# A change to a kernel

A Trainium2 kernel in raw Bass. Each change is traced through the code before it is run; then its result is given, and at the end why.

## The inputs

The reference program's inputs, by name, type and shape:

~~~text
x: float32 [6250, 256]
src: int32 [200000]
dst: int32 [200000]
edge_attr_128: float32 [200000, 128]
node_vec1: float32 [6250, 1]
node_vec1_n2: float32 [6250, 1]
L0_gnn_z_in: float32 [512, 256]
L0_gnn_z_out: float32 [512, 256]
L0_gnn_W_cent: float32 [1, 256]
L0_gnn_b_cent: float32 [256]
L0_gnn_W_vor: float32 [1, 256]
L0_gnn_b_vor: float32 [256]
L0_gnn_W_sum: float32 [128, 256]
L0_gnn_b_sum: float32 [256]
L0_ffn_router_w: float32 [8, 256]
L0_ffn_w1: float32 [8, 256, 256]
L0_ffn_b1: float32 [8, 256]
L0_ffn_w2: float32 [8, 256, 256]
L0_ffn_b2: float32 [8, 256]
L1_gnn_Wq: float32 [256, 256]
L1_gnn_bq: float32 [256]
L1_gnn_Wk: float32 [256, 256]
L1_gnn_bk: float32 [256]
L1_gnn_Wv: float32 [256, 256]
L1_gnn_bv: float32 [256]
L1_gnn_Wo: float32 [256, 256]
L1_gnn_bo: float32 [256]
L1_ffn_Wr: float32 [256, 8]
L1_ffn_br: float32 [8]
L1_ffn_W1: float32 [8, 256, 512]
L1_ffn_b1: float32 [8, 512]
L1_ffn_W2: float32 [8, 512, 256]
L1_ffn_b2: float32 [8, 256]
L1_ffn_gamma: float32 [256]
L1_ffn_beta: float32 [256]
~~~

## The kernel

This version passes the check below. Parts that the changes do not touch are left out, as marked.

~~~python
from contextlib import ExitStack
import concourse.bass as bass
from concourse import mybir
F32 = mybir.dt.float32
BF16 = mybir.dt.bfloat16
I32 = mybir.dt.int32
U32 = mybir.dt.uint32
ALU = mybir.AluOpType
ACT = mybir.ActivationFunctionType
AX = mybir.AxisListType
P = 128
N = 6250
E = 200000
D = 256
FE = 128
NB = -(-N // P)
LASTP = N - (NB - 1) * P
CB = 7
# ... lines 19 to 24 left out
SW = HEADS * HW + HEADS
# ... lines 26 to 38 left out
GB = 8
NP1 = 3
# ... lines 41 to 49 left out
RING_OH = 10
# ... lines 51 to 59 left out
RB = 4
# ... lines 61 to 70 left out
        self.eng, self.sem, self.n = eng, sem, 0
# ... lines 72 to 76 left out
    def then(self, ins):
        self.add(ins)
        self.wait()
# ... lines 80 to 84 left out
def allocate(nc, ctx):
# ... lines 86 to 88 left out
    m.sem = lambda name: ctx.enter_context(nc.semaphore(name))
# ... lines 90 to 105 left out
    m.zidx = sb("zidx", [P, 2, NB], I32)
# ... lines 107 to 112 left out
    m.big = sb("big", [P, 47552])
    return m
def cut(region, at, *dims, dt=None):
    size = 1
    for d in dims:
        size *= d
    words = size // 2 if dt == BF16 else size
    v = region[:, at:at + words]
    assert at + words <= region.shape[1], (at, words, region.shape)
    if dt is not None:
        v = v.bitcast(dt)
    names = "abcd"[:len(dims)]
    if len(dims) > 1:
        v = v.rearrange(f"p ({' '.join(names)}) -> p {' '.join(names)}", **{n: d for n, d in zip(names, dims)})
    return v, at + words
class SortPlan:
    def __init__(self, bufs, bits, places, before=None):
# ... lines 130 to 150 left out
def sort_vector(dve, v, plan, flip, half, s_step, s_turn, s_half, copies):
# ... lines 152 to 186 left out
    for j in range(7):
# ... lines 188 to 190 left out
        assert n == plan.flipped(j)
# ... lines 192 to 212 left out
        assert n == plan.turned(j)
# ... lines 214 to 231 left out
    assert n == plan.final
# ... lines 233 to 264 left out
def layout_first(m):
    z = Mem()
    at = 0
    z.x, at = cut(m.big, at, KC)
    z.y, at = cut(m.big, at, KC)
    z.half, at = cut(m.big, at, 1024)
    z.src, at = cut(m.big, at, EC, dt=I32)
    z.dst, at = cut(m.big, at, EC, dt=I32)
    z.eid, at = cut(m.big, at, EC, dt=I32)
    z.t1, at = cut(m.big, at, LM + 1, dt=I32)
    z.idx1, at = cut(m.big, at, L1, dt=I32)
    z.goes1, at = cut(m.big, at, L1)
    z.last1, at = cut(m.big, at, NP1, 3)
    z.prev1, at = cut(m.big, at, 1, dt=I32)
    z.pint, at = cut(m.big, at, 1, dt=I32)
    z.bits, at = cut(m.big, at, 8, dt=I32)
    z.rows, at = cut(m.big, at, RING1, GB, FE)
    z.zeros, at = cut(m.big, at, 1024)
    z.iota_jt, at = cut(m.big, at, P, GB, dt=BF16)
    z.zb, at = cut(m.big, at, P, dt=BF16)
    z.nlo, at = cut(m.big, at, EC, dt=BF16)
    z.nhi, at = cut(m.big, at, EC, dt=BF16)
    z.onehots = []
    for r in range(RING_OH - 2):
        q, at = onehot_layout(m, at)
        z.onehots.append(q)
    for half in (KC // 2, KC + KC // 2):
        q, end = onehot_layout(m, half)
        assert end <= half + KC // 2
        z.onehots.append(q)
    z.saved, at = cut(m.big, at, NP1 - 1, FE)
    z.hist, at = cut(m.big, at, NP1 + 1, P)
    z.cum, at = cut(m.big, at, NP1 + 1, P)
    z.nrow, at = cut(m.big, at, P)
    z.nrow_i, at = cut(m.big, at, P, dt=I32)
    z.ends, at = cut(m.big, at, NP1 + 1)
    z.offs, at = cut(m.big, at, NP1 + 1)
    z.table, at = cut(m.big, at, NP1 + 1, P, dt=I32)
    z.trash, at = cut(m.big, at, 2, P, dt=I32)
    z.node, at = cut(m.big, at, NB)
    z.turned, at = cut(m.big, at, 2 * NP1 + 3, 64)
    z.tmp, at = cut(m.big, at, 2, NB)
    z.padk, at = cut(m.big, at, NB, dt=I32)
    z.t2, at = cut(m.big, at, L2 + 1, dt=I32)
    z.prev2, at = cut(m.big, at, 1, dt=I32)
    z.rown, at = cut(m.big, at, RP)
    z.rowi, at = cut(m.big, at, RP, dt=I32)
    z.tails = []
    for _part in range(NP1):
        q, at = tail_layout(m, at, FE)
        z.tails.append(q)
    assert at <= m.big.shape[1] - NODE_WORDS
# ... lines 317 to 319 left out
    q.lo, at = cut(m.big, at, P, GB, dt=BF16)
    q.hi, at = cut(m.big, at, HI, GB, dt=BF16)
    return q, at
def make_keys(v, st, z, part):
    xi, yi = z.x.bitcast(I32), z.y.bitcast(I32)
    of = slice(EDGE_CUT[part], EDGE_CUT[part + 1])
# ... lines 326 to 330 left out
    at, n = PART_START[part], PART_COLS[part]
# ... lines 332 to 341 left out
def load_places(q, t, z, part, s_loaded):
    at, n = PART_KEYS[part], PART_COLS[part]
    q.dma_start(z.t1[:, 0:n + 1], bass.AP(tensor=t["keys1"].tensor, offset=at, ap=[[n, P], [1, n + 1]])).then_inc(s_loaded, 16)
    q.dma_start(z.prev1[1:P, :], bass.AP(tensor=t["keys1"].tensor, offset=at + n - 1, ap=[[n, P - 1], [1, 1]]),
# ... lines 346 to 352 left out
    sem = m.sem
# ... lines 354 to 432 left out
    q.cont, at = cut(m.big, at, 1)
    q.same, at = cut(m.big, at, 1)
    q.rep, at = cut(m.big, at, 1)
    q.look, at = cut(m.big, at, 1, dt=I32)
    q.row_i, at = cut(m.big, at, 1, dt=I32)
    q.row_f, at = cut(m.big, at, 1)
    q.to, at = cut(m.big, at, 1)
    q.to_i, at = cut(m.big, at, 1, dt=I32)
    q.eq, at = cut(m.big, at, P)
    q.main, at = cut(m.big, at, width)
    return q, at
def tail_groups(dve, v, st, q, last, bank, s_need, s_turned, s_look, done=0):
# ... lines 445 to 448 left out
    st.then(v.scalar_tensor_tensor(out=q.rep, in0=q.same, scalar=0.5, in1=q.cont, op0=ALU.is_lt, op1=ALU.mult))
# ... lines 450 to 459 left out
def attribute_sums(nc, m, t, w, z, f):
    sem, bank = m.sem, m.bank
    (_early, *later), plan = sort_plans(z, m.bank)
    s_g = [sem(f"attributes_gathered{r}") for r in range(RING1)]
    s_st = [sem(f"sums_stored{r}") for r in range(RING1)]
    s_scan, s_dve = sem("sum_steps"), sem("shadow_steps")
    s_oh, s_ohfree, s_hist = sem("count_onehots_ready"), sem("count_onehots_free"), sem("counts_ready")
    s_pre, s_offs, s_turn5 = sem("prefix_ends"), sem("prefix_offsets"), sem("prefix_turned")
    s_tab, s_tabst = sem("tables_ready"), sem("tables_stored")
    s_step, s_turn, s_half = m.sort_sems
    s_key, s_keys, s_t2 = sem("keys2_ready"), sem("keys2_stored"), sem("keys2_loaded")
    s_zero, s_trash = sem("query_rows_zeroed"), sem("spare_rows_zeroed")
    s_copied = sem("sums_copied")
    s_lkey, s_lkeys, s_lt1, s_late = sem("late_keys_ready"), sem("late_keys_stored"), sem("late_keys_loaded"), sem("late_places_ready")
    s_need, s_turned, s_look = sem("tail_nodes_ready"), sem("tail_nodes_turned"), sem("tail_look_ready")
    s_found, s_eq, s_prod = sem("tail_rows_found"), sem("tail_groups_ready"), sem("tail_products")
    s_main, s_fix, s_fixed = sem("tail_rows_loaded"), sem("tail_rows_ready"), sem("tail_rows_stored")
    HB, GH = EC // GB, GB // 2
    with nc.Block() as block:
        @block.gpsimd
        def _(pool):
            for b in range(B1):
                r = b % RING1
                if b * GB in PART_START[1:]:
                    pool.wait_ge(s_late, PART_START.index(b * GB))
                if b >= RING1:
                    pool.wait_ge(s_st[r], 16 * (b // RING1))
                    pool.wait_ge(s_scan, GB * (b - RING1 + 1))
                for k in range(GB):
                    c = b * GB + k
                    pool.indirect_dma_start(out=z.rows[:, r, k, :], out_offset=None, in_=w["edge_attr_128"][:, :],
                                            in_offset=bass.IndirectOffsetOnAxis(ap=z.idx1[:, c:c + 1], axis=0)
                                            ).then_inc(s_g[r], 16)
            pool.wait_ge(s_tabst, 32 * (NP1 + 1))
            for h, q in enumerate(z.tails):
# ... lines 495 to 500 stand in the diff
            pool.wait_ge(s_trash, 32)
# ... lines 502 to 511 stand in the diff
            sp.dma_start(t["sums"][PLACES:SUMROWS, :].rearrange("(p k) f -> p (k f)", p=43), z.zeros[0:43, 0:3 * FE]).then_inc(s_trash, 16)
            sp.dma_start(t["st"][ROWS:STROWS, :].rearrange("(p k) f -> p (k f)", p=43), z.zeros[0:43, 0:3 * SW]).then_inc(s_trash, 16)
            load_node_inputs(sp, f, w)
            for h in range(1, NP1):
                sp.wait_ge(s_lkey, h)
                store_keys(sp, t, later[h - 1], h, s_lkeys)
                sp.wait_ge(s_lkeys, 16 * h)
                load_places(sp, t, z, h, s_lt1)
            sp.wait_ge(s_tab, 1)
            for k, table in enumerate((*t["lastpos"], t["lastrow"])):
                sp.dma_start(table[0:SPARE, :].rearrange("(b p) o -> b (p o)", p=P), z.table[0:NB, k]).then_inc(s_tabst, 16)
                sp.dma_start(table[SPARE:SPARE + P, :].rearrange("(b p) o -> b (p o)", p=P), z.trash[0:1, k // NP1]).then_inc(s_tabst, 16)
            sp.wait_ge(s_key, 1)
            sp.dma_start(t["keys2"].rearrange("(p k) -> p k", p=P), plan.buf(plan.final).bitcast(I32)).then_inc(s_keys, 16)
            sp.wait_ge(s_keys, 16)
            sp.dma_start(z.t2, bass.AP(tensor=t["keys2"].tensor, offset=0, ap=[[L2, P], [1, L2 + 1]])).then_inc(s_t2, 16)
            sp.dma_start(z.prev2[1:P, :], bass.AP(tensor=t["keys2"].tensor, offset=L2 - 1, ap=[[L2, P - 1], [1, 1]]),
                         allow_slow_non_contiguous=True).then_inc(s_t2, 16)
            sp.wait_ge(s_tabst, 32 * (NP1 + 1))
            sp.wait_ge(s_trash, 32)
        def count(dve, v, u):
            k, b = u // HB, u % HB
            r, col = u % RING_OH, slice(b * GB, (b + 1) * GB)
            if u >= RING_OH:
                dve.wait_ge(s_ohfree, u - RING_OH + 1)
            v.tensor_tensor(z.onehots[r].lo, z.iota_jt, z.nlo[:, col].unsqueeze(1).to_broadcast([P, P, GB]), ALU.is_equal)
            v.tensor_tensor(z.onehots[r].hi, z.iota_jt[:, 0:HI, :], z.nhi[:, col].unsqueeze(1).to_broadcast([P, HI, GB]),
                            ALU.is_equal).then_inc(s_oh, 1)
        def shadow(dve, v, st):
            def codes(index):
                for lo in range(0, EC, 800):
                    part = slice(lo, lo + 800)
# ... lines 544 to 551 left out
            for h in range(1, NP1):
# ... lines 553 to 558 left out
                for n, cost in enumerate(sort_vector(dve, v, late, m.flip, z.half, s_step, s_turn, s_half, True)):
# ... lines 560 to 604 left out
            st.then(v.tensor_scalar(z.table[0:64], z.cum[0:64], -1.0, 0.0, ALU.add, ALU.max))
            for k in range(1, NP1):
                ins = v.tensor_scalar(z.table[0:64, k], z.table[0:64, k], float(P * PART_START[k]), None, ALU.add)
# ... lines 608 to 612 left out
            ind, cumr, rows = (z.turned[:, k, 0:NB] for k in (NP1, 2 * NP1 + 1, 2 * NP1 + 2))
# ... lines 614 to 625 left out
            st.add(v.tensor_scalar(m.zidx[:, 0, :], ind, float(DEG), None, ALU.min))
            st.add(v.tensor_scalar(m.zidx[:, 1, :], deg, float(DEG), None, ALU.min))
            st.add(v.scalar_tensor_tensor(out=pad, in0=rows, scalar=float(S), in1=deg, op0=ALU.mult, op1=ALU.subtract))
            st.then(v.tensor_tensor(cumr, cumr, rows, ALU.subtract))
            yield 2.5
            st.then(v.scalar_tensor_tensor(out=gap, in0=z.node, scalar=float(ROWS), in1=cumr, op0=ALU.add, op1=ALU.subtract))
            st.then(v.scalar_tensor_tensor(out=rows, in0=rows, scalar=0.5, in1=gap, op0=ALU.is_lt, op1=ALU.mult))
            st.then(v.tensor_tensor(m.firstrow[:, :], cumr, rows, ALU.add))
# ... lines 634 to 638 left out
            for lo in range(0, EC, 800):
                part = slice(lo, lo + 800)
# ... lines 641 to 651 left out
            for n, cost in enumerate(sort_vector(dve, v, plan, m.flip, z.half, s_step, s_turn, s_half, True)):
# ... lines 653 to 656 left out
            v.memset(z.prev2, 0).then_inc(s_key, 1)
# ... lines 658 to 677 left out
            for h, q in enumerate(z.tails):
# ... lines 679 to 682 left out
        def _(dve):
# ... lines 684 to 699 left out
            for b in range(B1):
                r = b % RING1
                dve.wait_ge(s_g[r], 16 * GB * (b // RING1 + 1))
                for k in range(GB):
# ... lines 704 to 709 left out
                    if c in PART_START:
                        scan.then(v.tensor_copy(own, z.rows[:, r, k, :]))
                        continue
                    scan.then(v.scalar_tensor_tensor(out=own, in0=sum_of((k - 1) % GB), scalar=z.goes1[:, c:c + 1],
                                                     in1=z.rows[:, r, k, :], op0=ALU.mult, op1=ALU.add))
# ... lines 715 to 722 left out
            for h, q in enumerate(z.tails):
                v.tensor_tensor(q.main, q.main, bank[7][:, h * P:(h + 1) * P], ALU.add).then_inc(s_fix, 1)
        @block.tensor
        def _(pe):
# ... lines 727 to 751 left out
                tr = pe.transpose(bank[6][0:64, (1 + k) * P:(2 + k) * P], z.turned[:, k], m.ident[:, :])
            tr.then_inc(s_offs, 1)
            pe.wait_ge(s_pre, 2)
            pe.matmul(bank[6][0:64, 0:NP1 + 1], lhsT=m.above[0:64, 0:64], rhs=z.ends[0:64, :], start=True, stop=True,
                      skip_group_check=True).then_inc(s_offs, 1)
            pe.wait_ge(s_pre, 3)
            for k, x in enumerate((*(z.cum[0:64, i] for i in range(NP1 + 1)), z.nrow[0:64, :])):
                tr = pe.transpose(bank[7][:, k * 64:(k + 1) * 64], x, m.ident[0:64, 0:64])
            tr.then_inc(s_turn5, 1)
            sort_tensor(pe, m, plan, s_step, s_turn)
            for h, q in enumerate(z.tails):
                pe.wait_ge(s_need, h + 1)
                pe.transpose(bank[6][:, 0:P], q.eq, m.ident[:, :]).then_inc(s_turned, 1)
            pe.wait_ge(s_eq, 1)
            pe.wait_ge(s_copied, 2 * B1)
            ends = (*(z.saved[:, h] for h in range(NP1 - 1)), z.rows[:, (B1 - 1) % RING1, GB - 1, :])
            for h, q in enumerate(z.tails):
                mm = pe.matmul(bank[7][:, h * P:(h + 1) * P], lhsT=q.eq, rhs=ends[h], start=True, stop=True, skip_group_check=True)
            mm.then_inc(s_prod, 1)
        @block.scalar
        def _(act):
            into = [t["sums"][P * at:P * (at + n), :].rearrange("(p k) f -> p k f", p=P) for at, n in zip(PART_START, PART_COLS)]
            qz = t["qrow"][0:ROWS, :].rearrange("(p k) d -> p (k d)", p=P)
            for b in range(B1):
                r = b % RING1
                part = sum(b * GB >= at for at in PART_START) - 1
                c = b * GB - PART_START[part]
                for k in range(2):
                    act.wait_ge(s_scan, min(GB * b + GH * (k + 1) + 1, GB * B1))
                    nc.scalar.activation(z.rows[:, r, GH * k:GH * (k + 1), :].rearrange("p k f -> p (k f)"), m.bank[2 + k][:, :],
                                         ACT.Copy).then_inc(s_copied, 1)
                act.wait_ge(s_copied, 2 * b + 2)
                act.dma_start(into[part][:, c:c + GB, :], z.rows[:, r]).then_inc(s_st[r], 16)
# ... lines 785 to 790 stand in the diff
    for b in range(CB):
        st.add(v.bn_stats(stats[:, b, :], x[:, b, :]))
    st.wait()
    st.add(v.tensor_copy(rstd[:, 0, 0:1], stats[:, 0, 0:1]))
    for b in range(CB):
        ins = v.bn_aggr(mv[:, b, :], stats[:, b, :])
    ins.then_inc(act_sem, 1)
    dve.wait_ge(back_sem, want_back)
    st.then(v.reciprocal(rstd[:, 1, :], rstd[:, 0, :]))
    for b in range(CB):
        st.add(v.tensor_scalar(out[:, b, :], x[:, b, :], mv[:, b, 0:1], rstd[:, 1, b:b + 1], ALU.subtract, ALU.mult))
    st.wait()
class Banks:
    def __init__(self, banks):
        self.banks, self.n = banks, 0
    def next(self):
        self.n += 1
        return self.banks[(self.n - 1) % len(self.banks)]
def node_inputs(m):
    f = Mem()
    at = m.big.shape[1] - NODE_WORDS
    f.w1, at = cut(m.big, at, 2, NE, D)
    f.w2, at = cut(m.big, at, 2, NE, D)
    f.wqkv, at = cut(m.big, at, 2, 3, D)
    f.wsum, at = cut(m.big, at, D)
    f.b1, at = cut(m.big, at, 2 * NE)
    f.router, at = cut(m.big, at, 2, NE)
    f.rowc, at = cut(m.big, at, 6, D)
    f.bkv, at = cut(m.big, at, 2 * D)
# ... lines 820 to 825 stand in the diff
NODE_WORDS = 2 * 2 * NE * D + 6 * D + D + 4 * NE + 6 * D + 3 * D + 2 * NB + CB * D
def load_node_inputs(act, f, w):
    for k in range(2):
        put(act.dma_start(f.w1[:, k], w["L0_ffn_w1"].rearrange("e (k p) f -> p k e f", p=P)[:, k]), f.loaded)
        put(act.dma_start(f.w2[:, k], w["L0_ffn_w2"].rearrange("e (k p) f -> p k e f", p=P)[:, k]), f.loaded)
    loads = [
        (f.wqkv[:, :, 0], w["L1_gnn_Wq"].rearrange("(k p) f -> p k f", p=P)),
        (f.wqkv[:, :, 1], w["L1_gnn_Wk"].rearrange("(k p) f -> p k f", p=P)),
        (f.wqkv[:, :, 2], w["L1_gnn_Wv"].rearrange("(k p) f -> p k f", p=P)),
        (f.wsum, w["L0_gnn_W_sum"]),
        (f.rowc[:, 0], w["L0_gnn_W_cent"].to_broadcast([P, D])),
        (f.rowc[:, 1], w["L0_gnn_b_cent"].unsqueeze(0).to_broadcast([P, D])),
        (f.rowc[:, 2], w["L0_gnn_W_vor"].to_broadcast([P, D])),
        (f.rowc[:, 3], w["L0_gnn_b_vor"].unsqueeze(0).to_broadcast([P, D])),
        (f.rowc[:, 4], w["L0_gnn_b_sum"].unsqueeze(0).to_broadcast([P, D])),
        (f.rowc[:, 5], w["L1_gnn_bq"].unsqueeze(0).to_broadcast([P, D])),
        (f.bkv[:, 0:D], w["L1_gnn_bk"].unsqueeze(0).to_broadcast([P, D])),
        (f.bkv[:, D:2 * D], w["L1_gnn_bv"].unsqueeze(0).to_broadcast([P, D])),
        (f.b2[0:NE, :], w["L0_ffn_b2"]),
    ]
    for dst, src in loads:
        put(act.dma_start(dst, src), f.loaded)
    for e in range(NE):
        put(act.dma_start(f.b1[:, 2 * e:2 * e + 2], w["L0_ffn_b1"][e, :].rearrange("(k p) -> p k", p=P),
                          allow_slow_non_contiguous=True), f.loaded)
    for k in range(2):
        put(act.dma_start(f.router[:, k, :], w["L0_ffn_router_w"][:, k * P:(k + 1) * P].rearrange("e p -> p e"),
                          allow_slow_non_contiguous=True), f.loaded)
    for k, name in enumerate(("node_vec1_n2", "node_vec1")):
        put(act.dma_start(f.nodes[:, k, 0:NB - 1], w[name][0:(NB - 1) * P, :].rearrange("(b p) o -> p (b o)", p=P),
                          allow_slow_non_contiguous=True), f.loaded)
        put(act.dma_start(f.nodes[0:LASTP, k, NB - 1:NB], w[name][(NB - 1) * P:N, :]), f.loaded)
    put(act.dma_start(f.x0, w["x"][0:CN, :].rearrange("(b p) d -> p b d", p=P)), f.s_x[0])
def node_stage(nc, m, t, w, f):
    sem = m.sem
    w1, w2, wqkv, wsum, b1, router = f.w1, f.w2, f.wqkv, f.wsum, f.b1, f.router
    rowc, bkv, b2, nodes = f.rowc, f.bkv, f.b2, f.nodes
    late_x, at = cut(m.big, 0, 2, CB, D)
# ... lines 864 to 871 stand in the diff
    qo, at = cut(m.big, at, CB, D)
    emb, at = cut(m.big, at, CB, D)
    tT, at = cut(m.big, at, 2, 2, CN)
    tTb, at = cut(m.big, at, 2, CN)
    hT, at = cut(m.big, at, 2, 2, CN)
    combT, at = cut(m.big, at, CN)
    bn, at = cut(m.big, at, 3, CB, 6)
    mv, at = cut(m.big, at, 3, CB, 2)
    rstd, at = cut(m.big, at, 3, 2, CB)
    lg, at = cut(m.big, at, CB, NE)
    top, at = cut(m.big, at, CB, NE)
    topi, at = cut(m.big, at, CB, NE, dt=U32)
    topf, at = cut(m.big, at, CB, NE)
    wts, at = cut(m.big, at, 3, CB)
    comb, at = cut(m.big, at, 2, CB, NE)
    comb2, at = cut(m.big, at, CB, NE)
    eps, at = cut(m.big, at, 2)
    assert at <= m.big.shape[1] - NODE_WORDS
# ... lines 890 to 896 stand in the diff
    s_x2 = [sem(f"x2_stored{r}") for r in range(3)]
    s_stats = [sem(f"norm_stats{k}") for k in range(3)]
    s_dev = [sem(f"norm_deviation{k}") for k in range(3)]
    s_af, s_ar = s["banks_for_scalar_filled"], s["banks_for_scalar_read"]
    s_vf, s_vr = s["banks_for_vector_filled"], s["banks_for_vector_read"]
    LOADS = 16 * (4 + 13 + NE + 2 + 4)
    RA = RV = 4
    def pairs(j):
        return range(2 * j, min(2 * j + 2, CB))
    with nc.Block() as block:
        @block.sync
        def _(sp):
            def load_x(c):
                r = c % 3
                if c >= 3:
                    sp.wait_ge(s["late_tokens_ready"], c - 2)
                    sp.wait_ge(s_x2[r], 16 * (c // 3))
                if c == NC - 1:
                    put(sp.dma_start(xs[r][:, 0:CB - 1], w["x"][c * CN:c * CN + (CB - 1) * P, :].rearrange(
                        "(b p) d -> p b d", p=P)), s_x[r])
                    put(sp.dma_start(xs[r][0:LASTP, CB - 1], w["x"][N - LASTP:N, :]), s_x[r])
                else:
                    put(sp.dma_start(xs[r], w["x"][c * CN:(c + 1) * CN, :].rearrange("(b p) d -> p b d", p=P)), s_x[r])
            load_x(1)
            load_x(2)
            for c in range(NC):
                sp.wait_ge(s_stats[2], c + 1)
                put(sp.dma_start(t["x2"][c * CN:(c + 1) * CN, :].rearrange("(b p) d -> p b d", p=P), xs[c % 3]), s_x2[c % 3])
                if c + 3 < NC:
                    load_x(c + 3)
                sp.wait_ge(s["kv_ready"], c + 1)
                put(sp.dma_start(t["kv"][c * CN:(c + 1) * CN, :].rearrange("(b p) d -> p b d", p=P), kvo), s["kv_stored"])
                put(sp.dma_start(t["qlin"][c * CN:(c + 1) * CN, :].rearrange("(b p) d -> p b d", p=P), qo), s["kv_stored"])
            sp.wait_ge(s["kv_stored"], NC * 32)
            for r in range(3):
                sp.wait_ge(s_x2[r], 16 * len(range(r, NC, 3)))
        @block.gpsimd
        def _(pool):
            def gather(c):
                for h in range(NP1):
                    for b in range(CB):
# ... lines 938 to 950 stand in the diff
                    col = slice(c * CB + b, c * CB + b + 1)
                    pool.indirect_dma_start(out=t["qrow"][:, :], out_offset=bass.IndirectOffsetOnAxis(
# ... lines 953 to 959 stand in the diff
            for c in range(NC - 3, NC):
                scatter(c)
            pool.wait_ge(s["q_scattered"], NC * CB * 16)
        @block.vector
        def _(dve):
            v = nc.vector
            pre = Steps(dve, s["node_setup_steps"])
            pre.add(v.memset(kvo[:, :, D:KW].rearrange("p b (h w) -> p b h w", w=HW)[:, :, :, HD], 1.0))
            pre.then(v.memset(eps, EPS))
            st = Steps(dve, s["node_steps"])
            ring = Banks(m.bank[4:8])
            def filled():
                bank = ring.next()
                dve.wait_ge(s_vf, ring.n)
                return bank
            def stats(k, x):
                for b in range(CB):
                    st.add(v.bn_stats(bn[:, k, b, :], x[:, b, :]))
                st.wait()
                for b in range(CB):
                    ins = v.bn_aggr(mv[:, k, b, :], bn[:, k, b, :])
                ins.then_inc(s_stats[k], 1)
            def normalize(k, c, x, out, done):
                dve.wait_ge(s_dev[k], c + 1)
                st.then(v.reciprocal(rstd[:, k, 1, :], rstd[:, k, 0, :]))
                for b in range(CB):
                    ins = v.tensor_scalar(out[:, b, :], x[:, b, :], mv[:, k, b, 0:1], rstd[:, k, 1, b:b + 1], ALU.subtract, ALU.mult)
                    if b < CB - 1:
                        st.add(ins)
                ins.then_inc(done[0], 1)
                st.wait()
                dve.wait_ge(done[0], done[1])
            def x_of(c):
                return xs[c % 3]
            def first_stats(c):
# ... lines 995 to 1001 stand in the diff
                st.wait()
                for h in range(1, NP1 - 1):
                    st.then(v.tensor_tensor(sg[:, 0], sg[:, 0], sg[:, h], ALU.add))
                v.tensor_tensor(sg[:, 0], sg[:, 0], sg[:, NP1 - 1], ALU.add).then_inc(s["sums_masked"], 1)
            def first_norm(c):
                normalize(0, c, x_of(c), tok, (s["tokens_ready"], 2 * c + 1))
                st.then(v.tensor_tensor(x_of(c), x_of(c), tok, ALU.add))
            def affine(c):
                for b in range(CB):
                    v.scalar_tensor_tensor(out=emb[:, b, :], in0=rowc[:, 0], scalar=nodes[:, 0, c * CB + b:c * CB + b + 1],
                                           in1=rowc[:, 1], op0=ALU.mult, op1=ALU.add)
                    ins = v.scalar_tensor_tensor(out=tok[:, b, :], in0=rowc[:, 2], scalar=nodes[:, 1, c * CB + b:c * CB + b + 1],
                                                 in1=rowc[:, 3], op0=ALU.mult, op1=ALU.add)
                ins.then_inc(s["affine_ready"], 1)
            def add_projected(c):
                for j in range(4):
                    bank = filled()
                    part = x_of(c)[:, 2 * j:2 * j + len(pairs(j)), :].rearrange("p b d -> p (b d)")
                    v.tensor_tensor(part, part, bank[:, 0:len(pairs(j)) * D], ALU.add).then_inc(s_vr, 1)
                dve.wait_ge(s_vr, ring.n)
            def add_terms(c):
                x = x_of(c)
                for b in range(CB):
                    st.add(v.scalar_tensor_tensor(out=x[:, b, :], in0=rowc[:, 4], scalar=m.outdeg[:, c * CB + b:c * CB + b + 1],
# ... lines 1026 to 1039 stand in the diff
            def choose(c):
                bank = filled()
                v.tensor_copy(lg, bank[:, 0:CB * NE].rearrange("p (b e) -> p b e", e=NE)).then_inc(s_vr, 1)
                dve.wait_ge(s_vr, ring.n)
                for b in range(CB):
                    st.add(v.max(top[:, b, :], lg[:, b, :]))
                st.wait()
                v.tensor_tensor(wts[:, 0], top[:, :, 1], top[:, :, 0], ALU.subtract).then_inc(s["gap_ready"], 1)
                for b in range(CB):
                    st.add(v.max_index(topi[:, b, :], top[:, b, :], lg[:, b, :]))
                st.wait()
                st.then(v.tensor_copy(topf, topi))
            def combine(c):
                own = comb[:, c % 2]
                dve.wait_ge(s["gap_exp"], c + 1)
                st.then(v.tensor_scalar(wts[:, 2], wts[:, 1], 1.0, None, ALU.add))
                st.then(v.reciprocal(wts[:, 2], wts[:, 2]))
                st.then(v.tensor_tensor(wts[:, 1], wts[:, 1], wts[:, 2], ALU.mult))
                st.add(v.tensor_tensor(own, m.iota[:, None, 0:NE].to_broadcast([P, CB, NE]),
                                       topf[:, :, 0:1].to_broadcast([P, CB, NE]), ALU.is_equal))
                st.then(v.tensor_tensor(comb2, m.iota[:, None, 0:NE].to_broadcast([P, CB, NE]),
                                        topf[:, :, 1:2].to_broadcast([P, CB, NE]), ALU.is_equal))
                st.add(v.tensor_tensor(own, own, wts[:, 2].unsqueeze(2).to_broadcast([P, CB, NE]), ALU.mult))
                st.then(v.tensor_tensor(comb2, comb2, wts[:, 1].unsqueeze(2).to_broadcast([P, CB, NE]), ALU.mult))
                v.tensor_tensor(own, own, comb2, ALU.add).then_inc(s["combine_ready"], 1)
                dve.wait_ge(s["combine_ready"], c + 1)
            def add_expert(c, e):
                x = x_of(c)
                for j in range(4):
                    bank = filled()
                    dve.wait_ge(s_vr, ring.n - 4)
                    for b in pairs(j):
                        ins = v.scalar_tensor_tensor(out=x[:, b, :], in0=bank[:, (b % 2) * D:(b % 2 + 1) * D],
                                                     scalar=comb[:, c % 2, b, e:e + 1], in1=x[:, b, :], op0=ALU.mult, op1=ALU.add)
                    ins.then_inc(s_vr, 1)
            def last_stats(c):
                dve.wait_ge(s_vr, ring.n)
                stats(2, x_of(c))
            def last_norm(c):
                normalize(2, c, x_of(c), tokb, (s["late_tokens_ready"], c + 1))
            def project(c, b):
                if b == 0 and c:
                    dve.wait_ge(s["kv_stored"], c * 32)
                    dve.wait_ge(s["q_scattered"], c * CB * 16)
                bank = filled()
                v.scalar_tensor_tensor(out=qo[:, b, :], in0=bank[:, 0:D], scalar=SCALE, in1=rowc[:, 5],
                                       op0=ALU.mult, op1=ALU.add).then_inc(s_vr, 1)
                bank = filled()
                v.tensor_tensor(kvo[:, b, 0:D], bank[:, 0:D], bkv[:, 0:D], ALU.add)
                v.tensor_tensor(kvo[:, b, D:KW].rearrange("p (h w) -> p h w", w=HW)[:, :, 0:HD],
                                bank[:, D:2 * D].rearrange("p (h d) -> p h d", d=HD),
                                bkv[:, D:2 * D].rearrange("p (h d) -> p h d", d=HD), ALU.add).then_inc(s_vr, 1)
                if b == CB - 1:
                    dve.wait_ge(s_vr, ring.n)
                    st.then(v.tensor_copy(bn[:, 2, 0, 0:1], mv[:, 2, 0, 0:1]))
                    v.tensor_copy(bn[:, 2, 0, 1:2], mv[:, 2, 0, 0:1]).then_inc(s["kv_ready"], 1)
# ... lines 1096 to 1107 stand in the diff
            for c in range(NC):
                before, after = c > 0, c + 1 < NC
                if before:
                    last_stats(c - 1)
                if after:
                    first_stats(c + 1)
                add_projected(c)
                add_expert(c, 0)
                if after:
                    mask_sums(c + 1)
                if before:
                    last_norm(c - 1)
                if after:
                    first_norm(c + 1)
                add_expert(c, 1)
                if after:
                    affine(c + 1)
                    add_projected(c + 1)
                if before:
                    project(c - 1, 0)
                add_expert(c, 2)
                if after:
                    add_terms(c + 1)
                if before:
                    project(c - 1, 1)
                    project(c - 1, 2)
# ... lines 1134 to 1139 stand in the diff
                if after:
                    second_norm(c + 1)
                if before:
                    project(c - 1, 4)
                add_expert(c, 5)
                if after:
                    choose(c + 1)
                if before:
                    project(c - 1, 5)
                add_expert(c, 6)
                if after:
                    combine(c + 1)
                if before:
                    project(c - 1, 6)
                add_expert(c, 7)
            last_stats(NC - 1)
            last_norm(NC - 1)
            for b in range(CB):
                project(NC - 1, b)
        @block.tensor
        def _(pe):
            to_act, to_dve = Banks(m.bank[0:4]), Banks(m.bank[4:8])
            def for_scalar():
                bank = to_act.next()
                if to_act.n > RA:
                    pe.wait_ge(s_ar, to_act.n - RA)
                return bank
            def for_vector():
                bank = to_dve.next()
                if to_dve.n > RV:
                    pe.wait_ge(s_vr, to_dve.n - RV)
                return bank
# ... lines 1172 to 1314 left out
        def _(act):
            a = nc.scalar.activation
            ring = Banks(m.bank[0:4])
            def filled():
                bank = ring.next()
                act.wait_ge(s_af, ring.n)
                return bank
            def deviation(k, c):
                act.wait_ge(s_stats[k], c + 1)
                a(rstd[:, k, 0, :], mv[:, k, :, 1], ACT.Sqrt, bias=eps[:, 0:1]).then_inc(s_dev[k], 1)
            def copy_turned(into, js):
                for j in js:
                    bank = filled()
                    n = len(pairs(j)) * P
                    a(into[:, :, 2 * j * P:2 * j * P + n], bank[:, :].rearrange("p (k n) -> p k n", k=2)[:, :, 0:n],
                      ACT.Copy).then_inc(s_ar, 1)
            def copy_sums():
                a(sgT[:, 0:512], filled()[:, :], ACT.Copy).then_inc(s_ar, 1)
                a(sgT[:, 512:CN], filled()[:, 0:CN - 512], ACT.Copy).then_inc(s_ar, 1)
            def copy_combine():
                a(combT[0:NE, 0:512], filled()[0:NE, :], ACT.Copy).then_inc(s_ar, 1)
                a(combT[0:NE, 512:CN], filled()[0:NE, 0:CN - 512], ACT.Copy).then_inc(s_ar, 1)
            def sigmoids(c):
                act.wait_ge(s["affine_ready"], c + 1)
                a(emb, emb, ACT.Sigmoid)
                a(tok, tok, ACT.Sigmoid).then_inc(s["sigmoids_ready"], 1)
            def gap(c):
                act.wait_ge(s["gap_ready"], c + 1)
                a(wts[:, 1], wts[:, 0], ACT.Exp).then_inc(s["gap_exp"], 1)
            def gelu(e):
                for f in range(2):
                    for h in range(2):
                        a(hT[:, e % 2, f, h * CN // 2:(h + 1) * CN // 2], filled()[:, 0:CN // 2],
                          ACT.Gelu, bias=b1[:, 2 * e + f:2 * e + f + 1]).then_inc(s_ar, 1)
# ... lines 1349 to 1356 stand in the diff
            gap(0)
            copy_combine()
            for c in range(NC):
                before, after = c > 0, c + 1 < NC
                gelu(1)
                if before:
                    deviation(2, c - 1)
                if after:
                    deviation(0, c + 1)
                gelu(2)
                if before:
                    copy_turned(tTb, (0, 1))
                if after:
                    copy_sums()
                gelu(3)
                if before:
                    copy_turned(tTb, (2, 3))
                gelu(4)
                if after:
                    sigmoids(c + 1)
                gelu(5)
                if after:
                    deviation(1, c + 1)
                gelu(6)
                if after:
                    copy_turned(tT[:, (c + 1) % 2], range(4))
                gelu(7)
                if after:
                    gap(c + 1)
                if after:
                    gelu(0)
                    copy_combine()
            deviation(2, NC - 1)
            copy_turned(tTb, range(4))
def attention(nc, m, t):
    sem, bank = m.sem, m.bank
    kv, at = cut(m.big, 0, RINGK, SB, KW)
    qr, at = cut(m.big, at, RING2, RB, D)
    state, at = cut(m.big, at, RING2, RB, SW)
    peak, at = cut(m.big, at, 2, HEADS, RB + 1)
    fresh, at = cut(m.big, at, HEADS, RB + 1)
    settled, at = cut(m.big, at, 2, HEADS, RB + 1)
    breaks, at = cut(m.big, at, B2, HEADS, RB + 1, dt=BF16)
    links, at = cut(m.big, at, B2, HEADS, RB + 1, dt=BF16)
    score, at = cut(m.big, at, 2, SB, HEADS)
    drop, at = cut(m.big, at, 2, HEADS)
    alpha, at = cut(m.big, at, 2, HEADS)
    tmp, at = cut(m.big, at, HEADS * HW)
    q0, at = cut(m.big, at, D)
    eqT, at = cut(m.big, at, P)
    contb, at = cut(m.big, at, P)
    gmax, at = cut(m.big, at, HEADS)
    dtail, at = cut(m.big, at, 2, HEADS)
    wtail, at = cut(m.big, at, 2, HEADS)
    q, at = tail_layout(m, at, SW)
# ... lines 1412 to 1436 left out
    end = state[:, (B2 - 1) % RING2, RB - 1, :]
    with nc.Block() as block:
        @block.gpsimd
        def _(pool):
            pool.indirect_dma_start(out=q0, out_offset=None, in_=t["qlin"][:, :],
                                    in_offset=bass.IndirectOffsetOnAxis(ap=m.q0idx[:, :], axis=0)).then_inc(s_q0, 16)
            for b in range(B2):
                r = b % RINGK
                for k in range(SB):
# ... lines 1446 to 1448 left out
                    pool.indirect_dma_start(out=kv[:, r, k, :], out_offset=None, in_=t["kv"][:, :],
                                            in_offset=bass.IndirectOffsetOnAxis(ap=m.idx2[:, c:c + 1], axis=0)
                                            ).then_inc(s_g[r], 16)
            pool.wait_ge(s_look, 1)
            pool.indirect_dma_start(out=q.row_i, out_offset=None, in_=t["lastrow"][:, :],
                                    in_offset=bass.IndirectOffsetOnAxis(ap=q.look, axis=0)).then_inc(s_found, 16)
# ... lines 1455 to 1457 left out
            pool.indirect_dma_start(out=q.main, out_offset=None, in_=t["st"][:, :],
                                    in_offset=bass.IndirectOffsetOnAxis(ap=q.row_i, axis=0)).then_inc(s_main, 16)
            pool.wait_ge(s_fix, 1)
            pool.indirect_dma_start(out=t["st"][:, :], out_offset=bass.IndirectOffsetOnAxis(ap=q.to_i, axis=0),
                                    in_=q.main, in_offset=None).then_inc(s_fixed, 16)
# ... lines 1463 to 1479 left out
        def _(dve):
# ... lines 1481 to 1577 left out
            v.tensor_tensor(heads(tmp), heads(end[:, 0:HEADS * HW]), wtail[:, 0].unsqueeze(2).to_broadcast([P, HEADS, HW]),
# ... lines 1579 to 1633 left out
def output_stage(nc, m, t, w, out):
    sem, bank = m.sem, m.bank
    x3, at = cut(m.big, 0, NC, CB, D)
    tT_all, at = cut(m.big, at, NC, 2, CN)
    rows, at = cut(m.big, at, 2, CB, SW)
    att, at = cut(m.big, at, 2, CB, D)
    aT, at = cut(m.big, at, 2, CN)
    tok, at = cut(m.big, at, CB, D)
    wo, at = cut(m.big, at, 2, D)
    bo, at = cut(m.big, at, D)
    bn, at = cut(m.big, at, CB, 6)
    mv, at = cut(m.big, at, NC, CB, 2)
    rstd, at = cut(m.big, at, NC, CB)
    dev, at = cut(m.big, at, CB)
    late_mv, at = cut(m.big, at, CB, 2)
    late_rstd, at = cut(m.big, at, 2, CB)
    den, at = cut(m.big, at, CB, HEADS)
    eps, at = cut(m.big, at, 2)
    sums, at = cut(m.big, at, 2, 2 * NC)
    msum, at = cut(m.big, at, 2)
    wr, at = cut(m.big, at, 2, NE)
    br, at = cut(m.big, at, NE)
    rt, at = cut(m.big, at, 12, NE)
    rti, at = cut(m.big, at, NE, dt=U32)
# ... lines 1658 to 1664 left out
    s_af, s_ar, s_vf, s_vr = s["turned_filled"], s["turned_read"], s["projected_filled"], s["projected_read"]
    quads = ((0, 4), (4, CB))
    with nc.Block() as block:
        @block.gpsimd
        def _(pool):
            for c in range(NC):
                if c >= 2:
                    pool.wait_ge(s["attended"], c - 1)
                for b in range(CB):
                    col = slice(c * CB + b, c * CB + b + 1)
                    pool.indirect_dma_start(out=rows[:, c % 2, b, :], out_offset=None, in_=t["st"][:, :],
                                            in_offset=bass.IndirectOffsetOnAxis(ap=m.lastrow[:, col], axis=0)
# ... lines 1677 to 1690 left out
        def _(dve):
# ... lines 1692 to 1695 left out
            def attended(c):
                own = rows[:, c % 2, :, 0:HEADS * HW].rearrange("p b (h w) -> p b h w", w=HW)
# ... lines 1698 to 1714 left out
            def add_projected(c):
                for j in range(4):
                    bk = ring.next()
                    dve.wait_ge(s_vf, ring.n)
                    e = min(2 * j + 2, CB)
                    part = x3[:, c, 2 * j:e, :].rearrange("p b d -> p (b d)")
                    v.tensor_tensor(part, part, bk[:, 0:(e - 2 * j) * D], ALU.add).then_inc(s_vr, 1)
                dve.wait_ge(s_vr, ring.n)
            def stats(c):
                for b in range(CB):
                    st.add(v.bn_stats(bn[:, b, :], x3[:, c, b, :]))
                st.wait()
                for b in range(CB):
                    ins = v.bn_aggr(mv[:, c, b, :], bn[:, b, :])
                ins.then_inc(s["o_norm_stats"], 1)
# ... lines 1730 to 1741 left out
            for c in range(NC):
                add_projected(c)
                stats(c)
# ... lines 1745 to 1782 left out
        def _(act):
# ... lines 1784 to 1793 left out
            def copy_tokens(c):
                for k in range(2):
                    for i, (lo, hi) in enumerate(quads):
# ... lines 1797 to 1819 left out
        def _(pe):
# ... lines 1821 to 1837 left out
            def project(turned):
                pe.wait_ge(s_ar, turned)
                for j in range(4):
                    bk = to_dve.next()
                    if to_dve.n > 3:
                        pe.wait_ge(s_vr, to_dve.n - 3)
# ... lines 1844 to 1861 left out
    w1, at = cut(m.big, at, 2, 2, F2)
    w2, at = cut(m.big, at, 2, 4, D)
    b1, at = cut(m.big, at, 2, 4)
    b2, at = cut(m.big, at, 2, D)
    gamma, at = cut(m.big, at, D)
    beta, at = cut(m.big, at, D)
    share, at = cut(m.big, at, 2)
    b2s, at = cut(m.big, at, D)
    wrow, at = cut(m.big, at, 2, P)
    hT, y, normed = aT, att[:, 1], att[:, 0]
    with nc.Block() as block:
        @block.sync
        def _(sp):
            for e in range(2):
                x = sp.value_load(rti[0:1, e:e + 1], min_val=0, max_val=NE - 1)
                sp.dma_start(w1[:, e], w["L1_ffn_W1"][bass.ds(x, 1), :, :].rearrange("o (k p) f -> p (o k) f", p=P)
                             ).then_inc(s["expert_weights"], 16)
                sp.dma_start(w2[:, e], w["L1_ffn_W2"][bass.ds(x, 1), :, :].rearrange("o (k p) f -> p (o k) f", p=P)
                             ).then_inc(s["expert_weights"], 16)
                sp.dma_start(b1[:, e], w["L1_ffn_b1"][bass.ds(x, 1), :].rearrange("o (k p) -> p (o k)", p=P),
                             allow_slow_non_contiguous=True).then_inc(s["expert_weights"], 16)
                sp.dma_start(b2[0:1, e], w["L1_ffn_b2"][bass.ds(x, 1), :]).then_inc(s["expert_weights"], 16)
            for dst, name in ((gamma, "L1_ffn_gamma"), (beta, "L1_ffn_beta")):
                sp.dma_start(dst, w[name].unsqueeze(0).to_broadcast([P, D])).then_inc(s["expert_weights"], 16)
            for c in range(NC - 1):
                sp.wait_ge(s["y_ready"], c + 1)
                sp.dma_start(out[bass.ds(c * CN, CN), :].rearrange("(b p) d -> p b d", p=P), y).then_inc(s["y_stored"], 16)
# ... lines 1889 to 2009 left out
INS = ["x", "src", "dst", "edge_attr_128", "node_vec1", "node_vec1_n2", "L0_gnn_z_in", "L0_gnn_z_out", "L0_gnn_W_cent",
# ... lines 2011 to 2028 left out
~~~

## The check

Each version is built for the chip and then run in the instruction-level simulator with its race detector on. The run must end, and the outputs must be finite and agree with the reference within bounds. A version can fail by a data race, a semaphore race, a deadlock, NaN or inf, wrong values, a read of memory that it has not written, or a refusal by the build. The simulator fills memory that was never written with NaN and refuses most reads of bytes that still belong to an earlier tile.

## Change 1, to the kernel above

~~~diff
--- before.py
+++ after.py
@@ -495,6 +495,8 @@
                 pool.wait_ge(s_look, h + 1)
                 pool.indirect_dma_start(out=q.row_i, out_offset=None, in_=t["lastpos"][h][:, :],
                                         in_offset=bass.IndirectOffsetOnAxis(ap=q.look, axis=0)).then_inc(s_found, 16)
+            pool.wait_ge(s_key, 1)
+            gather_degrees(pool, m, w, f, 0, range(0, 4))
             pool.wait_ge(s_found, 16 * NP1)
             for r in range(RING1):
                 pool.wait_ge(s_st[r], 16 * (B1 // RING1))
@@ -502,10 +504,12 @@
             for q in z.tails:
                 pool.indirect_dma_start(out=q.main, out_offset=None, in_=t["sums"][:, :],
                                         in_offset=bass.IndirectOffsetOnAxis(ap=q.row_i, axis=0)).then_inc(s_main, 16)
+            gather_degrees(pool, m, w, f, 0, range(4, 8))
             pool.wait_ge(s_fix, NP1)
             for h, q in enumerate(z.tails):
                 pool.indirect_dma_start(out=t["sums"][:, :], out_offset=bass.IndirectOffsetOnAxis(ap=q.to_i, axis=0),
                                         in_=q.main, in_offset=None).then_inc(s_fixed, 16)
+                gather_degrees(pool, m, w, f, 0, range(8 + 2 * h, 10 + 2 * h))
                 pool.wait_ge(s_fixed, 16 * (h + 1))
         @block.sync
         def _(sp):
@@ -785,6 +789,13 @@
                 if b < B2:
                     act.dma_start(qz[:, b * 1024:(b + 1) * 1024], z.zeros).then_inc(s_zero, 16)
             act.wait_ge(s_zero, 16 * B2)
+def gather_degrees(pool, m, w, f, c, which):
+    for i in which:
+        k, b = i // CB, i % CB
+        table, z = ((w["L0_gnn_z_in"], f.zin), (w["L0_gnn_z_out"], f.zout))[k]
+        pool.indirect_dma_start(out=z[:, b, :], out_offset=None, in_=table[:, :],
+                                in_offset=bass.IndirectOffsetOnAxis(ap=m.zidx[:, k, c * CB + b:c * CB + b + 1], axis=0)
+                                ).then_inc(f.rows, 16)
 def put(dma, sem, amount=16):
     dma.then_inc(sem, amount)
 def row_norm(dve, act_sem, back_sem, st, v, m, x, out, stats, mv, rstd, want_act, want_back):
@@ -820,6 +831,9 @@
     f.b2, at = cut(m.big, at, D)
     f.nodes, at = cut(m.big, at, 2, NB)
     f.x0, at = cut(m.big, at, CB, D)
+    f.zin, end = cut(m.big, 4 * CB * D, CB, D)
+    f.zout, end = cut(m.big, end, CB, D)
+    f.rows = m.sem("node_rows_gathered")
     f.loaded = m.sem("node_weights")
     f.s_x = [m.sem(f"x_loaded{r}") for r in range(3)]
     return f
@@ -864,8 +878,8 @@
     xs = [f.x0, late_x[:, 0], late_x[:, 1]]
     tok, at = cut(m.big, at, CB, D)
     tokb, at = cut(m.big, at, CB, D)
-    zin, at = cut(m.big, at, CB, D)
-    zout, at = cut(m.big, at, CB, D)
+    assert at == 4 * CB * D
+    zin, zout, at = f.zin, f.zout, at + 2 * CB * D
     sg, at = cut(m.big, at, NP1, CB, FE)
     sgT, at = cut(m.big, at, CN)
     kvo, at = cut(m.big, at, CB, KW)
@@ -890,7 +904,7 @@
     SCALE = float(HD) ** -0.5
     names = ("node_setup_steps", "node_steps", "affine_ready", "sigmoids_ready",
              "sums_masked", "tokens_ready", "late_tokens_ready", "gap_ready", "gap_exp", "combine_ready", "x1_ready",
-             "kv_ready", "kv_stored", "q_scattered", "node_rows_gathered",
+             "kv_ready", "kv_stored", "q_scattered",
              "banks_for_scalar_filled", "banks_for_scalar_read", "banks_for_vector_filled", "banks_for_vector_read")
     s = {n: sem(n) for n in names}
     s_x = f.s_x
@@ -938,13 +952,9 @@
                         col = slice(c * CB + b, c * CB + b + 1)
                         pool.indirect_dma_start(out=sg[:, h, b, :], out_offset=None, in_=t["sums"][:, :],
                                                 in_offset=bass.IndirectOffsetOnAxis(ap=m.lastpos[:, h, col], axis=0)
-                                                ).then_inc(s["node_rows_gathered"], 16)
-                for k, (table, z) in enumerate(((w["L0_gnn_z_in"], zin), (w["L0_gnn_z_out"], zout))):
-                    for b in range(CB):
-                        col = slice(c * CB + b, c * CB + b + 1)
-                        pool.indirect_dma_start(out=z[:, b, :], out_offset=None, in_=table[:, :],
-                                                in_offset=bass.IndirectOffsetOnAxis(ap=m.zidx[:, k, col], axis=0)
-                                                ).then_inc(s["node_rows_gathered"], 16)
+                                                ).then_inc(f.rows, 16)
+                if c:
+                    gather_degrees(pool, m, w, f, c, range(2 * CB))
             def scatter(c):
                 pool.wait_ge(s["kv_ready"], c + 1)
                 for b in range(CB):
@@ -953,7 +963,10 @@
                         ap=m.firstrow[:, col], axis=0), in_=qo[:, b, :], in_offset=None).then_inc(s["q_scattered"], 16)
             gather(0)
             for c in range(1, NC):
-                pool.wait_ge(s["x1_ready"], c)
+                if c == 1:
+                    pool.wait_ge(s_vr, 4)
+                else:
+                    pool.wait_ge(s["x1_ready"], c - 1)
                 gather(c)
                 if c >= 3:
                     scatter(c - 3)
@@ -995,7 +1008,7 @@
                 dve.wait_ge(s_x[c % 3], 16 * (c // 3 + 1) + (16 if c == NC - 1 else 0))
                 stats(0, x_of(c))
             def mask_sums(c):
-                dve.wait_ge(s["node_rows_gathered"], (c + 1) * (NP1 + 2) * CB * 16)
+                dve.wait_ge(f.rows, (c + 1) * (NP1 + 2) * CB * 16)
                 for h in range(NP1):
                     st.add(v.tensor_tensor(sg[:, h], sg[:, h], m.haspart[:, h, c * CB:(c + 1) * CB].unsqueeze(2).to_broadcast([P, CB, FE]),
                                            ALU.mult))
@@ -1026,14 +1039,18 @@
                                                   in1=x[:, b, :], op0=ALU.mult, op1=ALU.add))
                 st.wait()
                 st.then(v.tensor_tensor(x, x, zin, ALU.add))
-                v.tensor_tensor(x, x, zout, ALU.add).then_inc(s["x1_ready"], 1)
-                dve.wait_ge(s["x1_ready"], c + 1)
+                if c == 0:
+                    st.then(v.tensor_tensor(x, x, zout, ALU.add))
+                else:
+                    v.tensor_tensor(x, x, zout, ALU.add).then_inc(s["x1_ready"], 1)
+                    dve.wait_ge(s["x1_ready"], c)
             def add_sigmoids(c):
                 x = x_of(c)
                 dve.wait_ge(s["sigmoids_ready"], c + 1)
                 st.then(v.tensor_tensor(x, x, emb, ALU.add))
                 st.then(v.tensor_tensor(x, x, tok, ALU.add))
-                stats(1, x)
+            def second_stats(c):
+                stats(1, x_of(c))
             def second_norm(c):
                 normalize(1, c, x_of(c), tok, (s["tokens_ready"], 2 * c + 2))
                 st.then(v.tensor_tensor(x_of(c), x_of(c), tok, ALU.add))
@@ -1096,12 +1113,14 @@
             first_stats(0)
             dve.wait_ge(f.loaded, LOADS)
             pre.then(v.tensor_scalar(rowc[:, 5], rowc[:, 5], SCALE, None, ALU.mult))
-            mask_sums(0)
             first_norm(0)
             affine(0)
-            add_projected(0)
+            dve.wait_ge(f.rows, 2 * CB * 16)
             add_terms(0)
             add_sigmoids(0)
+            mask_sums(0)
+            add_projected(0)
+            second_stats(0)
             second_norm(0)
             choose(0)
             combine(0)
@@ -1134,6 +1153,7 @@
                 add_expert(c, 3)
                 if after:
                     add_sigmoids(c + 1)
+                    second_stats(c + 1)
                 if before:
                     project(c - 1, 3)
                 add_expert(c, 4)
@@ -1349,8 +1369,8 @@
             act.wait_ge(s["node_setup_steps"], 2)
             act.wait_ge(f.loaded, LOADS)
             deviation(0, 0)
+            sigmoids(0)
             copy_sums()
-            sigmoids(0)
             deviation(1, 0)
             copy_turned(tT[:, 0], range(4))
             gelu(0)
~~~

### Trace

1. Hunks in order.
 - Pool, `attribute_sums`: `pool.wait_ge(s_key, 1)`, then degree gathers 0..3; later 4..7; then 8..9, 10..11, 12..13 in the tail loop.
 - New `gather_degrees`: indirect DMAs into `f.zin`/`f.zout`, indexed by `m.zidx`, each adding 16 to `f.rows`.
 - `node_inputs`: cuts `f.zin`, `f.zout` at 4·CB·D and creates semaphore `f.rows`.
 - `node_stage`: `zin, zout` alias those; an assert on `at`; the old semaphore name removed.
 - Pool `gather(c)`: sums gathers add to `f.rows`; degree gathers only for c ≥ 1; the gate is `s_vr` 4 for c = 1, otherwise `x1_ready` c-1.
 - DVE: `mask_sums` waits on `f.rows`; `add_terms(0)` no longer increments `x1_ready`; `stats(1, x)` becomes `second_stats`; the prologue is reordered with a new wait `2 * CB * 16`.
 - Loop: `second_stats(c + 1)` follows `add_sigmoids`. ACT: `sigmoids(0)` moves before `copy_sums()`.

2. Addresses. CB·D = 1792. `late_x` takes 0..3584, `tok` goes to 5376 and `tokb` to 7168, which is 4·1792, so the assert holds. `f.zin` is 7168..8960 and `f.zout` 8960..10752. `at + 2 * CB * D` leaves `sg` where it was. No growth.

3. What do those words hold in the first stage? KC and EC are defined in omitted lines. 128 rows must hold 200000 edges, and the sort suggests KC = 2048; the code loop step of 800 suggests EC = 1600. Then x, y and half end at 5120, src at 6720, dst at 8320, eid at 9920, with `t1` next and perhaps the first columns of `idx1`. Could a live read be overwritten? Keys for the second sort are made before the sort, and `s_key` is raised by `v.memset(z.prev2, 0).then_inc(s_key, 1)` after it. `t1` feeds the late places, before that point in the DVE sequence. If `idx1` is touched, only its low columns are: the words to 10752 are at most 831 minus LM of them. Gathers using those columns were finished when DVE scanned them, and the pool waits `s_scan, GB * (b - RING1 + 1)` as it cycles. `goes1` starts after `t1` and all columns of `idx1`, beyond 10752. Of what the printed code reads after `s_key`, `t2`, `prev2`, tails, saved and rows are all higher. Lines 658-677 are left out; nothing printed shows a read of src, dst or eid there.

4. Are the indices ready? `m.zidx` halves are written by `st.add(...)` before a `st.then`, well before the sort and `s_key`. The pool's wait on `s_key` orders them. Each index is a `[P, 1]` column; i = 0..13 gives k = i // 7, b = i % 7, which covers both tables once. The slices 0..4, 4..8, 8..10, 10..12, 12..14 total 14.

5. Does the extra wait close a cycle? At that point the pool has issued all B1 gathers. `s_key` needs DVE, PE and sort steps and scans fed by those gathers; none needs a later pool instruction except the tail main rows, used for `s_fix`, after the shadow. No cycle.

6. Semaphore `f.rows`, first stage: 14 gathers × 16 = 224. What waits for them in `attribute_sums`? The pool's printed `wait_ge` calls after them are on `s_found`, `s_st`, `s_trash`, `s_fix` and `s_fixed`. Gathers 12 and 13 are issued just after the third scatter, then `pool.wait_ge(s_fixed, 48)` waits for the scatter alone. So some degree gathers may still be in flight after the pool's last printed wait in the block. DMAs already stay in flight over a block end here: `load_node_inputs` adds to `f.loaded`, waited only in `node_stage`.

7. Semaphore `f.rows`, second stage. The pool begins with `gather(0)`: for h in 0..2, b in 0..6, one indirect DMA each with `.then_inc(f.rows, 16)`, that is 21 × 16 = 336 more. No wait in the pool's section of this block precedes it: the printed body of `gather` has none, and the call stands directly before the `for c in range(1, NC)` loop. DVE meanwhile does `first_norm(0)`, `affine(0)`, then `dve.wait_ge(f.rows, 2 * CB * 16)`, that is 224. Can other increments meet 224? With degree gather 13 outstanding, 13·16 = 208 plus one completed sums gather reaches 224. The increments are also spread over 16 engines, so partial counts mix. Is completion in issue order? The Trainium skill's DMA page says nothing orders DMAs across the 16 engines, that on one engine an earlier descriptor may still be writing when a later one completes, and that two DMAs in flight sharing one semaphore can let a wait pass early. A strongly ordered increment covers earlier writes of its own engine, but the count sums sixteen engines, so fast engines can fill in for a slow one. By its count alone, the wait does not identify the degree gathers.

8. What follows the wait: `add_terms(0)` reads `zin` in `st.then(v.tensor_tensor(x, x, zin, ALU.add))` and then `zout`. Gather 13 writes `zout[:, 6]`. `mask_sums(0)`, which waits for all 35·16 = 560, now comes after `add_terms(0)`. Before the change that full count came first. So by its count alone the wait can be met by different increments, and the `zout` read loses its order.

9. Is the same fault present at other waits? `mask_sums(0)` waits 560 = 14 + 21 gathers. `gather(1)` is issued after `s_vr` 4, raised by `add_projected(0)`, after that wait: exact. `mask_sums(1)` waits 1120; `gather(2)` waits `x1_ready` 1, raised in `add_terms(1)`. For c = 6, the gate is 5 from `add_terms(5)`. All exact.

10. Buffer reuse at c = 1: `s_vr` 4 comes after `add_terms(0)` has read `zin`/`zout` and after the projection that used `sgT`, so `sg` is consumed. `x1_ready` goes up at c = 1..6, and `dve.wait_ge(s["x1_ready"], c)` matches. Closed.

11. ACT and DVE order in the prologue: `sigmoids(0)` waits `affine_ready` 1, given before `mask_sums(0)`; `add_sigmoids(0)` waits `sigmoids_ready` 1, which now precedes `copy_sums`. ACT does not need the PE sums before the sigmoids. `second_stats(0)` then feeds `deviation(1, 0)`. The additions to x are only reordered. No deadlock and no wrong term.

12. Weighing. Space, indices, later counts and ordering close. The remaining fault is likely the wait at 224 on `f.rows`, with 560 possible and no printed wait on `f.rows` between the first 14 and the next 21 gathers. Its direct form would be a semaphore race; an unordered `zout` read would be its consequence. In real timing the degree gathers would probably finish earlier, so failure rests on the detector judging the order. The forecast is a semaphore race.

Verdict before the run: it fails with a semaphore race (chance of passing: 27 in 100).

### Result

The version passed the check. It also gave the right result on a Trainium2 chip.

## Why change 1 passed

A near version deadlocked:

~~~text
DeadlockException: Deadlock detected!
simulate(): machine quiescent with 56 timeline(s) still parked — deadlock:
  core 0 I-18468: parked on SemWait { wait: SyncWait { sync_type: semaphore, id: 176, ant_name: Some("norm_stats2"), wait_mode: sem_ge_imm, wait_value: Some(1), wait_reg: None }, receive_overhead_ns: 0 }
  core 0 I-18586: parked on SemWait { wait: SyncWait { sync_type: semaphore, id: 170, ant_name: Some("banks_for_vector_read"), wait_mode: sem_ge_imm, wait_value: Some(4), wait_reg: None }, receive_overhead_ns: 8 }
[cut]
~~~

From that version to this one:

~~~diff
--- before.py
+++ after.py
@@ -1370,6 +1370,6 @@
             act.wait_ge(f.loaded, LOADS)
             deviation(0, 0)
+            sigmoids(0)
             copy_sums()
-            sigmoids(0)
             deviation(1, 0)
             copy_turned(tT[:, 0], range(4))
~~~

The easiest place to break was the new prologue order. DVE now runs `add_sigmoids(0)` before `mask_sums(0)`, and `add_sigmoids(0)` waits for `sigmoids_ready`. ACT executes its waits in program order.

In the near version ACT calls `copy_sums()` first, which waits in `filled()` for a bank holding the turned sums. PE needs `sums_masked` for those (likely, since its lines are left out). DVE raises `sums_masked` only in `mask_sums(0)`, behind its own wait for the sigmoids. ACT, PE and DVE then wait in a circle.

The moved `sigmoids(0)` cuts it. It needs only `affine_ready`, raised by `affine(0)` before either wait.

The message fits but prints only two of 56 timelines. `banks_for_vector_read` at 4 is likely the pool's `pool.wait_ge(s_vr, 4)`, since `add_projected(0)` is never reached. `norm_stats2` at 1 is the sync engine's first store wait. Both are victims. The rule comes from the code, and the two-line diff with the message confirms it.

The wait `dve.wait_ge(f.rows, 2 * CB * 16)` was accepted by the checker. Why it was accepted is not shown. One correct chip run does not prove that count safe on every schedule.

The trace in hindsight. Steps 7, 8 and 12 led to the wrong forecast. Step 7 counted correctly: 14 × 16 = 224, with 21 × 16 = 336 more from `gather(0)`. It then assumed that gather 13 could still be outstanding when the first gather of the next block completes, and that the checker would report this. No printed line or run shows either.

The Trainium skill's DMA page does warn that two DMAs in flight that share one semaphore can fill each other's counts. The passing version still has that shared count; a failure from it is not run. Step 8's "the `zout` read loses its order" was stated as fact when no printed line or run shows it. Step 12 itself noted that the degree gathers would probably finish earlier, yet ranked the race as the outcome.

Step 11 found the line that mattered, "which now precedes `copy_sums`", but did not work out the opposite order. The printed `copy_sums`, `filled` and new DVE prologue would have pointed to that circle and to the reason for the ACT edit, though the PE link is in lines left out.

To carry over. When a producer or consumer is moved in one engine's prologue, walk the waits of every other in-order engine that exchanges semaphores with it, and check that their order moved to match. Before forecasting a failure from an early fill of a shared DMA count, show that the DMAs that share it can be in flight together.
